# A change to a kernel

A Trainium2 kernel in raw Bass. Each change is traced through the code before it is run; then its result is given, and at the end why.

## The kernel

This version passes the check below. Parts that the changes do not touch are left out, as marked.

~~~python
from contextlib import ExitStack, contextmanager
import math
import concourse.bass as bass
from concourse import mybir
F32 = mybir.dt.float32
BF16 = mybir.dt.bfloat16
F16 = mybir.dt.float16
I32 = mybir.dt.int32
U8 = mybir.dt.uint8
ALU = mybir.AluOpType
ACT = mybir.ActivationFunctionType
AX_X = mybir.AxisListType.X
DVE_ENGINE = mybir.EngineType.DVE
ENGINES = {"SP": mybir.EngineType.SP, "ACT": mybir.EngineType.Activation}
P = 128
N, E, D = 3750, 123750, 128
REL, BASES = 32, 8
HEADS, CH = 8, 16
MUL, HID, LEN = 32, 100, 10
BLKS = -(-N // P)
# ... lines 21 to 28 left out
SB = 8
SBATCHES = -(-E // (P * SB))
EC = SB * SBATCHES
TAIL = E - (P - 1) * EC
# ... lines 33 to 39 left out
UNIT = 3
# ... lines 41 to 44 left out
PIECE = TILES // PIECES
# ... lines 46 to 63 left out
class Env:
# ... lines 65 to 71 left out
    def own_signals(self):
# ... lines 73 to 76 left out
        self.nc.clear_and_free_semaphores([self.signals.pop(n).sem for n in used])
# ... lines 78 to 82 left out
    def sb(name, shape, dt):
        return ctx.enter_context(nc.sbuf_tensor(f"{tag}_{name}", shape, dt))
    def ps(name, shape, dt):
        return ctx.enter_context(nc.psum_tensor(f"{tag}_{name}", shape, dt))
# ... lines 87 to 89 left out
def over_rows(ap, count):
    return ap.unsqueeze(1).to_broadcast([ap.shape[0], count, ap.shape[1]])
# ... lines 92 to 119 left out
        sb, ps = stage_memory(nc, ctx, "setup")
# ... lines 121 to 186 left out
def sort_edges(env, inp, dst, records, relation_layers, weights_dram, table):
    nc = env.nc
    with ExitStack() as ctx:
        sb, ps = stage_memory(nc, ctx, "sort")
        parts = {
            "recs": sb("recs", [P, EC, REC], F32),
            "lo": sb("lo", [P, EC], F16),
            "hi": sb("hi", [P, EC], F16),
# ... lines 195 to 200 left out
        lo_rows = nc.dram_tensor("lo_rows", (EC, P), F16, kind="Internal").ap()
        count_edges(env, inp, dst, records, relation_layers, weights_dram, lo_rows, parts)
        place_edges(env, records, lo_rows, table, parts)
def one_hots(dve, to, values, digits):
    wide = values.rearrange("p (q i) -> p q i", i=4).unsqueeze(2).to_broadcast(list(to.shape))
    return dve.tensor_tensor(to, wide, digits.unsqueeze(1).to_broadcast(list(to.shape)), ALU.is_equal)
def count_edges(env, inp, dst, records, layers, weights_dram, lo_rows, parts):
# ... lines 208 to 212 left out
    span = 25 * SB
# ... lines 214 to 221 left out
    with ExitStack() as ctx:
        sb, ps = stage_memory(nc, ctx, "count")
# ... lines 224 to 229 left out
        low = sb("low", [P, EC], F16)
        top = sb("top", [P, EC], F16)
        hot_low = sb("hot_low", [P, bufs, quads, half_p, 4], F16)
        hot_top = sb("hot_top", [P, bufs, quads, tops, 4], F16)
        iota_wide = sb("iota_wide", [P, half_p, 4], F16)
        above_odd = sb("above_odd", [half_p, P], F32)
        ident = sb("ident", [P, P], F16)
        lo_t = sb("lo_t", [SBATCHES, SB, P], F16)
# ... lines 238 to 248 left out
        turn_ps = ps("turn", [P, 1024], F16)
# ... lines 250 to 259 left out
        def _(sp):
            def load_attrs(piece):
                for to, name, size in ((ea_in, "edge_attr_4", 4), (len_in, "edge_attr_10", LEN)):
# ... lines 263 to 266 left out
                    left = min(piece.stop, TAIL) - piece.start
                    at = (P - 1) * EC + piece.start
                    sp.dma_start(to[P - 1:P, 0:left, :], inp[name][at:at + left, :].rearrange("(p c) k -> p c k", p=1)
                                 ).then_inc(s["attrs_loaded"], 16)
            sp.wait_ge(s["tails"], 1)
            for half in range(halves):
                for k, (frm, coeff) in enumerate(layers):
                    part = half * len(layers) + k
                    own = slice(part * BASES, (part + 1) * BASES)
                    features = slice(half * D // halves, (half + 1) * D // halves)
                    sp.dma_start(coeff_t[own, part * REL:(part + 1) * REL], coeff.rearrange("r b -> b r"),
                                 allow_slow_non_contiguous=True).then_inc(s["mix_loaded"], 16)
                    sp.dma_start(basis[own, :], frm[:, features, :].rearrange("b d f -> b (d f)")).then_inc(s["mix_loaded"], 16)
# ... lines 280 to 359 left out
        def _(pe):
# ... lines 361 to 367 left out
            for b in range(batches):
                pe.wait_ge(s["hot"], b + 1)
                for k in range(CB):
                    mm = pe.matmul(cnt[0:half_p, 0:tops], hot_low[:, b % bufs, k // 4, :, k % 4],
                                   hot_top[:, b % bufs, k // 4, :, k % 4], start=b + k == 0,
                                   stop=b == batches - 1 and k == CB - 1)
                mm.then_inc(s["counted"], 1)
                if 2 <= b < chunks + 2:
                    mix(b - 2)
                if b == 1:
                    pe.wait_ge(s["prepared"], 1)
                    for j in range(SB):
                        mm = pe.transpose(turn_ps[0:SBATCHES, j * P:(j + 1) * P], lo[:, j * SBATCHES:(j + 1) * SBATCHES], ident[:, :])
                    mm.then_inc(s["lo_turned"], 1)
            pe.wait_ge(s["above_made"], 2)
            pe.wait_ge(s["count1_ready"], 1)
            for i, weights in enumerate((env.above[0:half_p, :], above_odd[:, :])):
                pe.matmul(sums[:, 0:BLKS], weights, count1[:, i, :], start=i == 0, stop=i == 1)
            for i in range(2):
                mm = pe.matmul(sums[:, BLKS:2 * BLKS], env.ones[0:half_p, :], count1[:, i, :], start=False, stop=True,
                               skip_group_check=True)
            mm.then_inc(s["summed"], 1)
        @block.scalar
        def _(act):
            act.copy(ident[:, :], env.ident[:, :])
            act.wait_ge(s["split"], 1)
            act.copy(lo[:, :], lo_i)
            act.copy(hi[:, :], hi_i).then_inc(s["prepared"], 1)
            act.copy(recs[:, :, R_DST], dst[:, :])
            act.copy(lo_f32[:, :], lo_i).then_inc(s["prepared"], 1)
            act.wait_ge(s["lo_turned"], 1)
            act.copy(lo_t[:, :, :].rearrange("r j e -> r (j e)"), turn_ps[0:SBATCHES, :]).then_inc(s["lo_copied"], 1)
            for c in range(chunks):
                group, k = c // 2, c % 2
                act.wait_ge(s["mixed"], c + 1)
                if group >= 2 and k == 0:
                    act.wait_ge(mix_stored[group % 2], 16 * halves * (group // 2))
                act.copy(mixed[:, group % 2, k * cols:(k + 1) * cols], mix_ps[c % 4][:, :]).then_inc(s["mix_copied"], 1)
                if c == 1:
                    act.wait_ge(s["loaded"], 4 * 3 * 16)
                    act.copy(recs[:, :, R_SRC], ints["src"][:, :])
                    act.copy(recs[:, :, R_W], floats["w"][:, :])
                    act.copy(recs[:, :, R_W1], floats["w1"][:, :])
                if c in stage_after:
                    i = stage_after.index(c)
                    width = pieces[i].stop - pieces[i].start
                    act.wait_ge(s["attrs_loaded"], 6 * 16 * (i + 1))
                    act.copy(recs[:, pieces[i], R_EA:R_EA + 4], ea_in[:, 0:width, :])
                    act.copy(recs[:, pieces[i], R_LEN:R_LEN + LEN], len_in[:, 0:width, :]).then_inc(s["attrs_staged"], 1)
        @block.gpsimd
        def _(pool):
            pool.memset(above_odd[:, :], 1.0).then_inc(s["above_made"], 1)
            pool.wait_ge(s["above_made"], 1)
            pool.affine_select(out=above_odd[:, :], in_=above_odd[:, :], compare_op=ALU.is_gt, fill=0.0, base=-half_p,
                               pattern=[[1, P]], channel_multiplier=-1).then_inc(s["above_made"], 1)
            pool.memset(recs[:, :, R_START], 0.0)
            pool.memset(node_rec[:, :, :], 0.0)
            pool.memset(pad_rec[:, :, :], 0.0).then_inc(s["node_recs"], 1)
            pool.wait_ge(s["node_recs"], 1)
            pool.memset(node_rec[:, :, R_START:R_START + 1], 1.0)
            for col, mult in ((R_SRC, 1), (R_DST, 1), (R_TAB, REL)):
                pool.iota(node_rec[:, :, col], pattern=[[P * mult, BLKS]], base=0, channel_multiplier=mult,
                          allow_small_or_imprecise_dtypes=True)
            pool.memset(pad_rec[:, :, R_DST:R_DST + 1], float(N))
            pool.memset(pad_rec[:, :, R_START:R_START + 1], 1.0).then_inc(s["node_recs"], 1)
def place_edges(env, records, lo_rows, table, parts):
    nc = env.nc
    recs, lo, hi, lo_f32, node_row, node_rec, base, space = parts.values()
    row_bufs, lo_bufs = 4, 3
    weights = space[:, 0:REL * D]
    cols, piece = 512, 2048
    chunks, per_batch = REL * D // cols, 2
    made_at = 1
    halves = BLKS * REL * D // piece
    with ExitStack() as ctx:
        sb, ps = stage_memory(nc, ctx, "place")
        lo_wide = sb("lo_wide", [P, lo_bufs, SB, P], F16)
        hot_lo = sb("hot_lo", [P, 2, SB, P], F16)
        hot_lo_t = sb("hot_lo_t", [P, 2, SB, P], F16)
        earlier = sb("earlier", [P, 2, SB, P], F16)
# ... lines 448 to 454 stand in the diff
        rows = sb("rows", [P, row_bufs, SB], I32)
# ... lines 456 to 462 stand in the diff
        digits, above, lane = fixed[:, 0:P], fixed[:, P:2 * P], fixed[:, 2 * P:2 * P + 1]
        turn_ps = ps("turn", [P, 512], F32)
        s = {n: env.sig(f"place_{n}").sem for n in (
            "hot", "based", "added", "taken_copied", "owned", "rows_ready", "self_written", "x_turned", "x_ready",
            "table_made", "table_out")}
        lo_in = [env.sig(f"place_lo_in{j}").sem for j in range(lo_bufs)]
        scattered = [env.sig(f"place_scattered{j}").sem for j in range(row_bufs)]
        stored = [env.sig(f"place_stored{j}").sem for j in range(3)]
        table_rows = table.rearrange("(n h r) f -> n h (r f)", h=2, r=REL // 2)
        block = ctx.enter_context(nc.Block(no_gpsimd_drain=True))
        def table_chunks(b):
            return range(max(0, (b - made_at) * per_batch), min(BLKS * chunks, (b - made_at + 1) * per_batch))
        @block.sync
        def _(sp):
            def load_lo(b):
                if b >= lo_bufs:
                    sp.wait_ge(s["hot"], b - lo_bufs + 1)
                sp.dma_start(lo_wide[:, b % lo_bufs, :, :].rearrange("p k e -> p (k e)"),
                             lo_rows[b * SB:(b + 1) * SB, :].rearrange("k e -> (k e)").partition_broadcast(P)
                             ).then_inc(lo_in[b % lo_bufs], 16)
            def store(half):
                sp.wait_ge(s["table_out"], 4 * half + 4)
                sp.dma_start(table_rows[half // 2 * P:(half // 2 + 1) * P, half % 2, :], made[half % 3]).then_inc(stored[half % 3], 16)
            half = 0
            for b in range(SBATCHES):
                load_lo(b)
                while half < halves and 4 * half + 4 <= max(0, (b - lo_bufs - made_at) * per_batch):
                    store(half)
                    half += 1
            for last in range(half, halves):
                store(last)
            for j in range(3):
                sp.wait_ge(stored[j], 16 * len(range(j, halves, 3)))
        @block.vector
        def _(dve):
            def find_hots(b):
                j = b % 2
                now = slice(b * SB, (b + 1) * SB)
                wide = lo_wide[:, b % lo_bufs, :, :]
                dve.tensor_tensor(hot_lo[:, j, :, :], over_rows(digits, SB), over_columns(lo[:, now], P), ALU.is_equal)
                dve.tensor_tensor(hot_hi[:, j, :, :], over_rows(digits[:, 0:BLKS], SB), over_columns(hi[:, now], BLKS), ALU.is_equal)
                dve.wait_ge(lo_in[b % lo_bufs], 16 * (b // lo_bufs + 1))
                dve.tensor_tensor(hot_lo_t[:, j, :, :], wide, lane.unsqueeze(2).to_broadcast([P, SB, P]), ALU.is_equal)
                for k in range(SB):
                    op = dve.scalar_tensor_tensor(earlier[:, j, k, :], wide[:, k, :], lo_f32[:, b * SB + k:b * SB + k + 1], above,
                                                  ALU.is_equal, ALU.mult)
                op.then_inc(s["hot"], 1)
            def find_base(b):
                j, old, new = b % 2, base[:, (b + 1) % 2, :], base[:, b % 2, :]
                if b == 0:
# ... lines 513 to 521 stand in the diff
                j = b % 2
                dve.wait_ge(s["owned"], b + 1)
                dve.tensor_tensor(picked[:, :, :], own[j][:, :, 0:BLKS], hot_hi[:, j, :, :], ALU.mult)
                dve.drain()
                dve.tensor_reduce(slot[:, :], picked[:, :, :], AX_X, ALU.add)
                dve.drain()
                dve.tensor_scalar(slot_i[:, 0, :], slot[:, :], float(MIDDLE), None, ALU.add)
                dve.drain()
                if b >= row_bufs:
                    dve.wait_ge(scattered[b % row_bufs], 16 * SB * (b // row_bufs))
                slot_rows(dve, rows[:, b % row_bufs, :], *(slot_i[:, m, :] for m in range(3))).then_inc(s["rows_ready"], 1)
            dve.tensor_copy(digits, env.iota_row[:, :])
            dve.tensor_copy(above, env.above[:, :])
            dve.tensor_reduce(lane, env.below[:, :], AX_X, ALU.add)
            dve.drain()
            find_hots(0)
            for b in range(SBATCHES):
                find_base(b)
                if b:
                    pick_slots(b - 1)
                if b + 1 < SBATCHES:
                    find_hots(b + 1)
            pick_slots(SBATCHES - 1)
        @block.tensor
        def _(pe):
            def turn_x(blk):
                if blk:
                    pe.wait_ge(s["x_ready"], blk)
                pe.transpose(turn_ps[:, 0:P], env.x[:, blk, :], env.ident[:, :]).then_inc(s["x_turned"], 1)
            def make_table(n):
                blk, c = n // chunks, n % chunks
                if c == 0:
                    pe.wait_ge(s["x_ready"], blk + 1)
                if n >= 2:
                    pe.wait_ge(s["table_out"], n - 1)
                pe.matmul(out_ps[n % 2][:, :], x_t[:, blk % 2, :], weights[:, c * cols:(c + 1) * cols], start=True,
                          stop=True).then_inc(s["table_made"], 1)
                if c == 0 and blk + 1 < BLKS:
                    turn_x(blk + 1)
            turn_x(0)
            for b in range(SBATCHES):
                j = b % 2
# ... lines 564 to 585 stand in the diff
                act.wait_ge(s["x_turned"], blk + 1)
                act.copy(x_t[:, blk % 2, :], turn_ps[:, 0:P]).then_inc(s["x_ready"], 1)
            def keep_table(n):
                half, at = n // 4, n % 4 * cols
                act.wait_ge(s["table_made"], n + 1)
                if half >= 3 and n % 4 == 0:
                    act.wait_ge(stored[half % 3], 16 * (half // 3))
                act.copy(made[half % 3][:, at:at + cols], out_ps[n % 2][:, :]).then_inc(s["table_out"], 1)
                if n % chunks == 0 and n // chunks + 1 < BLKS:
# ... lines 595 to 606 stand in the diff
                m = P if b < BLKS - 1 else LAST
                pool.indirect_dma_start(records, bass.IndirectOffsetOnAxis(ap=node_row[0:m, b:b + 1], axis=0),
                                        node_rec[0:m, b, :], None).then_inc(s["self_written"], 16)
            for b in range(SBATCHES):
                pool.wait_ge(s["rows_ready"], b + 1)
                for k in range(SB):
                    pool.indirect_dma_start(records, bass.IndirectOffsetOnAxis(ap=rows[:, b % row_bufs, k:k + 1], axis=0),
                                            recs[:, b * SB + k, :], None).then_inc(scattered[b % row_bufs], 16)
            pool.wait_ge(s["self_written"], 16 * BLKS)
            for j in range(row_bufs):
                pool.wait_ge(scattered[j], 16 * SB * len(range(j, SBATCHES, row_bufs)))
class Beside:
    def memory(self, sb, ps):
        pass
    def sync(self, sp):
        pass
    def act(self, act):
        pass
    def pool_at(self, pool, t):
        pass
    LISTS_AT = -1
    def pe_first(self, pe):
        pass
    def pe_at(self, pe, t):
        pass
    def clear(self, dve, acc):
        dve.memset(acc[:, :, :], 0.0)
    def dve_at(self, dve, t):
        pass
def small_tensors(env):
    def keep(name, shape):
        return env.keep(name, shape, F32)
    env.rel_bias = keep("rel_bias", [P, 1])
    env.gcn_w = keep("gcn_w", [P, D])
    env.gcn_bias = keep("gcn_bias", [P, D])
    env.gat_w = [keep(f"gat_w{k}", [P, TABLE_WIDTH]) for k in range(2)]
    env.gat_bias1 = keep("gat_bias1", [P, 1])
    env.gat_bias2 = keep("gat_bias2", [P, D])
    env.attr = keep("attr", [P, BLKS])
    env.wy = keep("wy", [P, D])
    env.w_out = keep("w_out", [P, 4, D])
    env.fc1 = keep("fc1", [8 * LEN, 8, HID])
    env.w2 = keep("w2", [HID, D + 2 * MUL])
class ReloadAndPrepare(Beside):
    WEIGHTS_AT, X_AT, X_STEP = 140, 90, 4
    LISTS_AT = 5 * PIECES
    def __init__(self, env, inp, records, weights_dram, weights, acc):
        self.env, self.inp, self.records, self.weights_dram, self.weights, self.acc = env, inp, records, weights_dram, weights, acc
    def memory(self, sb, ps):
        env = self.env
        self.rec = self.acc[:, 1, 0:3 * PIECE * REC].rearrange("p (j q k) -> p j q k", j=3, k=REC)
        self.dst = sb("dst", [P, FIRSTS * P], F32)
        self.att = sb("att", [P, 2, 2], F32)
        self.per_head = sb("per_head", [P, 2, 2 * HEADS], F32)
        self.w_t = sb("w_t", [P, 2, P], F32)
        self.wy_in = sb("wy_in", [P, D], F32)
        self.w_in = sb("w_in", [P, 4, 4, MUL], F32)
        self.fc2_in = sb("fc2_in", [HID, 4 * MUL], F32)
        self.base_ps = ps("base", [P, 2, 256], F32)
        self.turn_ps = ps("turn", [P, 512], F32)
        self.small_ps = ps("small", [P, 512], F32)
        self.s = {n: env.sig(f"prep_{n}").sem for n in (
            "dst_ready", "based", "placed", "indexed", "weighed", "x_turned", "x_kept", "zeroed", "small_in", "big_in",
            "att_ready", "w_turned", "w_kept", "scored", "firsts")}
        self.got = [env.sig(f"prep_got{j}").sem for j in range(3)]
    def sync(self, sp):
        env, inp, s = self.env, self.inp, self.s
        rows = self.records.rearrange("(p q) k -> p q k", p=P)
        for c in range(PIECES):
            if c >= 3:
                sp.wait_ge(s["placed"], c - 2)
                sp.wait_ge(s["weighed"], c - 2)
            sp.dma_start(self.rec[:, c % 3, :, :], rows[:, c * PIECE:(c + 1) * PIECE, :]).then_inc(self.got[c % 3], 16)
            if c == 2:
                sp.dma_start(env.rel_bias[:, :], inp["L0_gnn_bias2"].rearrange("(f o) -> f o", o=1)).then_inc(s["big_in"], 16)
        sp.dma_start(self.weights[:, :, :], self.weights_dram.rearrange("r (d f) -> d r f", d=D)).then_inc(s["big_in"], 16)
        def column(name):
            return inp[name].rearrange("h (c o) -> (h c) o", o=1)
        def vectors(m):
            return slice(MUL + m, D, 3)
# ... lines 687 to 713 left out
    def act(self, act):
        env, s = self.env, self.s
        def weigh(c):
            own = slice(c * PIECE, (c + 1) * PIECE)
            act.wait_ge(self.got[c % 3], 16 * (c // 3 + 1))
            act.copy(env.w1[:, own], self.rec[:, c % 3, :, R_W1])
            act.copy(env.w[:, own], self.rec[:, c % 3, :, R_W])
            act.copy(env.start[:, own], self.rec[:, c % 3, :, R_START]).then_inc(s["weighed"], 1)
# ... lines 722 to 730 left out
        act.copy(self.w_t[:, :, :].rearrange("p k d -> p (k d)"), self.small_ps[:, 0:2 * P]).then_inc(s["w_kept"], 1)
        act.wait_ge(s["scored"], 1)
        for k in range(2):
            act.copy(env.gat_w[k][:, D:], self.small_ps[:, 256 + 32 * k:256 + 32 * k + 2 * HEADS])
# ... lines 735 to 774 left out
    def take(self, dve, c):
        env, s, rec = self.env, self.s, self.rec[:, c % 3, :, :]
        own = slice(c * PIECE, (c + 1) * PIECE)
        dve.wait_ge(self.got[c % 3], 16 * (c // 3 + 1))
        dve.tensor_copy(env.tab_idx[:, own], rec[:, :, R_TAB]).then_inc(s["indexed"], 1)
        dve.tensor_copy(self.dst[:, own], rec[:, :, R_DST]).then_inc(s["dst_ready"], 1)
        dve.tensor_copy(env.win[:, 2 + own.start:2 + own.stop], rec[0:1, :, R_DST])
        dve.tensor_copy(env.src_idx[:, own], rec[:, :, R_SRC])
        dve.wait_ge(s["based"], c + 1)
        dve.tensor_tensor(env.dst_rel[:, own], self.dst[:, own], self.base_ps[:, c % 2, 0:PIECE],
# ... lines 785 to 825 left out
def second_table(env, weights, table, hidden, bias):
# ... lines 827 to 829 left out
    with ExitStack() as ctx:
        sb, ps = stage_memory(nc, ctx, "table2")
# ... lines 832 to 840 left out
        def _(act):
# ... lines 842 to 847 left out
            with act.Fori(0, BLKS // 2) as i:
                for h in range(2):
# ... lines 850 to 852 left out
                    for c in range(0, chunks, 2):
                        act.wait_ge(s["made"], blk * chunks + (2 * chunks + c + 1))
                        act.copy(row[:, h, c * cols:(c + 1) * cols], out_ps[c % 4][:, :]).then_inc(s["out_act"], 1)
# ... lines 856 to 910 left out
class RowByRow:
# ... lines 912 to 914 left out
    def __init__(self, env, tag, kind, first, count, idx, table, sb, numbers):
# ... lines 916 to 920 left out
        lane = 32 * list(ENGINES).index(kind)
# ... lines 922 to 957 left out
def sum_over_slots(env, tag, idx, table, weight, acc, aside, degree=False, beside=None, banks=BANKS, stream=0):
# ... lines 959 to 962 left out
    with ExitStack() as ctx:
        sb, ps = stage_memory(nc, ctx, tag)
# ... lines 965 to 971 left out
        names = ("hot_ready", "multiplied", "added")
# ... lines 973 to 1006 left out
        def _(dve):
# ... lines 1008 to 1019 left out
            dve.drain().then_inc(s["added"], banks)
            for t in range(HOTS - 1):
                build(t)
            for g in groups:
                starts = window_starts(env, g)
                for t in tiles(g):
# ... lines 1026 to 1028 left out
                    dve.wait_ge(s["added"], v["added"](t + banks))
                    window = acc[:, :, bass.ds(starts[t % SLOT_BUFS], P)]
                    dve.tensor_tensor(window, window, sums[t % banks][:, 0:parts * P].rearrange("p (a n) -> p a n", a=parts),
                                      ALU.add).then_inc(s["added"], 1)
# ... lines 1033 to 1037 left out
        def _(pe):
            beside.pe_first(pe)
            for t in range(USED):
# ... lines 1041 to 1049 left out
                pe.wait_ge(s["added"], v["added"](t + 1))
# ... lines 1051 to 1056 left out
        for n, count in (("hot_ready", USED), ("multiplied", USED), ("added", USED + banks)):
# ... lines 1058 to 1062 left out
def find_spread(dve, env, own):
    (even_mean, even_m2), (odd_mean, odd_m2) = ((env.stats[:, own, k + 1], env.stats[:, own, k + 2]) for k in (0, 3))
    dve.tensor_tensor(env.spread[:, own], even_mean, odd_mean, ALU.subtract)
    dve.tensor_tensor(env.mean[:, own], even_mean, odd_mean, ALU.add)
    dve.tensor_tensor(env.rstd[:, own], even_m2, odd_m2, ALU.add)
    dve.drain()
    dve.scalar_tensor_tensor(env.spread[:, own], env.spread[:, own], 0.25, env.spread[:, own], ALU.mult, ALU.mult)
    dve.drain()
    return dve.scalar_tensor_tensor(env.rstd[:, own], env.rstd[:, own], 1.0 / D, env.spread[:, own], ALU.mult, ALU.add)
def find_shift(dve, env, own):
    dve.reciprocal(env.rstd[:, own], env.rstd[:, own])
    dve.drain()
    return dve.scalar_tensor_tensor(env.shift[:, own], env.mean[:, own], -0.5, env.rstd[:, own], ALU.mult, ALU.mult)
# ... lines 1076 to 1089 left out
def finish_layer(env, tag, how, table, weights=None, width=None, scale=None):
    nc = env.nc
    with ExitStack() as ctx:
        sb, ps = stage_memory(nc, ctx, tag)
# ... lines 1094 to 1099 left out
        s = {n: env.sig(f"{tag}_{n}").sem for n in (
            "made", "freed", "measured", "rooted", "shifted", "normed", "normed_last", "turned", "kept", "applied", "taken", "taken_dve", "stored")}
# ... lines 1102 to 1111 left out
        def wait_taken(eng, u):
            if u in taken_by_dve:
                eng.wait_ge(s["taken_dve"], taken_by_dve.index(u) + 1)
            else:
                eng.wait_ge(s["taken"], taken_by_act.index(u) + 1)
# ... lines 1117 to 1200 left out
        def _(act):
# ... lines 1202 to 1207 left out
            def keep(u):
# ... lines 1209 to 1211 left out
                act.copy(x_t[:, u % 2, :], turn[u % 2][:, 0:UNIT * P]).then_inc(s["kept"], 1)
            def root(g):
                act.wait_ge(s["measured"], g + 1)
                own = pair_blocks(g)
                act.activation(env.rstd[:, own], env.rstd[:, own], ACT.Sqrt, bias=env.eps[:, 0:1]).then_inc(s["rooted"], 1)
            def take(u):
                act.wait_ge(s["applied"], u + 1)
                to, frm = out_rows(u)
                if scale is None:
                    act.copy(to, frm).then_inc(s["taken"], 1)
# ... lines 1222 to 1224 left out
                last.then_inc(s["taken"], 1)
# ... lines 1226 to 1238 left out
        def _(sp):
            count = 0
            for g in range(PAIRS):
                last = g == PAIRS - 1
                for part in ((2 * g,), (2 * g + 1,)) if last else ((2 * g, 2 * g + 1),):
                    own, u = slice(part[0] * UNIT, (part[-1] + 1) * UNIT), part[-1]
# ... lines 1245 to 1254 left out
                    sp.dma_start(table.rearrange("(b p) f -> p b f", p=P)[:, own, :], frm[:, own, :]).then_inc(s["stored"], 16)
# ... lines 1256 to 1277 left out
class GraphSum(Beside):
# ... lines 1279 to 1297 left out
    def act(self, act):
        for q in self.quads():
            cols = slice(q * 512, min(NPAD, q * 512 + 512))
            act.wait_ge(self.s["x_turned"], q + 1)
            act.copy(self.acc[:, 0, cols], self.turn_ps[:, 0:cols.stop - cols.start]).then_inc(self.s["x_kept"], 1)
        for g in range(GRPS):
            act.wait_ge(self.s["kept"], g + 1)
            act.copy(self.wide[:, :, :], over_columns(self.env.start[:, g * SLOT_BUFS:(g + 1) * SLOT_BUFS], HEADS)).then_inc(self.s["wide"], 1)
    def clear(self, dve, acc):
# ... lines 1307 to 1320 left out
        dve.tensor_tensor(x, x, over_rows(self.env.gcn_bias[:, :], BLKS), ALU.add)
# ... lines 1322 to 1335 left out
    def dve_at(self, dve, t):
# ... lines 1337 to 1347 left out
        if t == self.CROSSING_AT - 8:
# ... lines 1349 to 1352 left out
            dve.tensor_tensor(self.by_tile[:, 0:TILES].rearrange("p (g k) -> p g k", k=SLOT_BUFS),
                              over_columns(self.row_crossed[:, :], SLOT_BUFS), over_rows(self.env.tile_mask[:, :], GRPS),
# ... lines 1355 to 1391 left out
def attend(env, tag, table, flags, first_dst, acc, added_to_x=None):
    nc = env.nc
    width = D + 2 * HEADS
    with ExitStack() as ctx:
        sb, ps = stage_memory(nc, ctx, tag)
# ... lines 1397 to 1424 left out
        names = ("arrived", "scores_staged", "turned", "kept", "ends_ready", "folded", "chained", "spread", "shifted",
                 "exped", "p_turned", "p_ready", "wide_ready", "dist_ready", "hot_ready", "scaled_ready", "multiplied", "added")
# ... lines 1427 to 1457 left out
        def _(act):
            def take_scores(g, f, turn):
# ... lines 1460 to 1464 left out
                act.copy(scores[:, f, 0, four, :], rows[:, bufs, D:D + HEADS])
                act.copy(scores[:, f, 1, four, :], rows[:, bufs, D + HEADS:width]).then_inc(s["scores_staged"], 1)
            def stage_resets(g):
                act.copy(next_reset[:, :], flags["reset"][:, bass.ds(g * P + 1, P)])
# ... lines 1469 to 1474 left out
            def keep_numerators(g, f):
                act.wait_ge(s["p_turned"], g + v["p_turned"](1))
                act.copy(p_col[:, :], p_ps[f][:, 0:P])
                act.copy(factor[:, f, :], factor_ps).then_inc(s["p_ready"], 1)
                act.wait_ge(s["p_ready"], g + v["p_ready"](1))
                for turn in turns_of(g):
                    act.copy(p_wide[:, f, 4 * turn:4 * turn + 4, :].rearrange("p k (h c) -> p (k h) c", c=CH),
# ... lines 1482 to 1522 left out
        def _(dve):
# ... lines 1524 to 1569 left out
            if added_to_x is not None:
                x = env.x[:, 0:BLKS, :]
                dve.tensor_tensor(x, x, over_rows(added_to_x, BLKS), ALU.add)
# ... lines 1573 to 1576 left out
            dve.drain().then_inc(s["added"], 1)
            dve.wait_ge(firsts["gathered"].sem, firsts["gathered"].at(16 * FIRSTS))
            for j in range(FIRSTS):
                last = dve.tensor_tensor(first_wide[:, j, :, :], over_rows(first_rows[:, j, D + HEADS:width], SLOT_BUFS),
# ... lines 1581 to 1587 left out
            def add(tile, buf, start):
                dve.wait_ge(s["multiplied"], tile + v["multiplied"](held - 1))
                dve.wait_ge(s["added"], tile + v["added"](1))
# ... lines 1591 to 1595 left out
                dve.tensor_tensor(others, others, bank[:, :, 1:P], ALU.add).then_inc(s["added"], 1)
# ... lines 1597 to 1616 left out
        def _(pe):
# ... lines 1618 to 1646 left out
            def group(g, f, last=False):
                next_f = (f + 1) % PHASES
                pe.wait_ge(s["p_ready"], g + v["p_ready"](1))
                for k in range(tiles_of(g)):
# ... lines 1651 to 1665 left out
                    pe.wait_ge(s["added"], tile + v["added"](1))
# ... lines 1667 to 1676 left out
        for n, count in (("arrived", USED), ("scores_staged", turns), ("turned", USED_GRPS + PHASES), ("kept", USED_GRPS + 1),
# ... lines 1678 to 1680 left out
                         ("scaled_ready", USED), ("multiplied", USED + held), ("added", USED + 3)):
# ... lines 1682 to 1688 left out
        mm = pe.matmul(to[:, b * HEADS:(b + 1) * HEADS], acc[:, 1, b * P:(b + 1) * P], env.ident[:, 0:P:CH], start=True, stop=True)
# ... lines 1690 to 1694 left out
def between_attentions(env, acc, table):
# ... lines 1696 to 1698 left out
    with ExitStack() as ctx:
        sb, ps = stage_memory(nc, ctx, "between")
# ... lines 1701 to 1708 left out
        s = {n: env.sig(f"between_{n}").sem for n in ("picked", "inverted", "widened", "spread", "divided", "hidden", "applied", "taken", "stored")}
# ... lines 1710 to 1713 left out
        def _(pe):
# ... lines 1715 to 1722 left out
            def apply(u):
                pe.wait_ge(s["hidden"], u + 1)
                if u >= 4:
                    pe.wait_ge(s["taken"], u - 3)
# ... lines 1727 to 1738 left out
        def _(dve):
            def take(u):
                dve.wait_ge(s["applied"], u + 1)
                dve.tensor_copy(*out_rows(u)).then_inc(s["taken"], 1)
# ... lines 1743 to 1755 left out
        def _(act):
            def widen(u):
                if u >= 3:
                    act.wait_ge(s["spread"], u - 2)
                own = inverse[:, u * UNIT * HEADS:(u + 1) * UNIT * HEADS]
                act.copy(wide[:, u % 3, :, :], over_columns(own, CH)).then_inc(s["widened"], 1)
# ... lines 1762 to 1772 left out
        def _(sp):
            for g in range(PAIRS):
                own = slice(2 * g * UNIT, 2 * (g + 1) * UNIT)
                sp.wait_ge(s["taken"], 2 * g + 2)
                sp.dma_start(table.rearrange("(b p) f -> p b f", p=P)[:, own, :], rows[:, own, :]).then_inc(s["stored"], 16)
# ... lines 1778 to 1802 left out
    def sb(name, shape, dt=F32):
        return ctx.enter_context(env.nc.sbuf_tensor(f"flags_{name}", shape, dt))
# ... lines 1805 to 1814 left out
def convolve(env, tag, table, records, fc1, w2, acc):
# ... lines 1816 to 1819 left out
    with ExitStack() as ctx:
        sb, ps = stage_memory(nc, ctx, tag)
# ... lines 1822 to 1835 left out
        names = ("loaded", "loaded_second", "loaded_third", "arrived", "tail_zeroed", "lens_staged", "lens_turned", "lens_ready", "hidden_made",
                 "hidden_ready", "w_made", "dist_ready", "hot_ready", "hot_dve", "rows_ready", "message_ready", "multiplied", "added")
# ... lines 1838 to 1863 left out
        def _(act):
            def stage_lens(octet, u):
                act.copy(lens[:, u, :, :], rec[:, bass.ds(octet * 8, 8), R_LEN:REC]).then_inc(s["lens_staged"], 1)
            def keep_lens(octet, u):
                act.wait_ge(s["lens_turned"], octet + 1)
                act.copy(lens_t[:, u, :], lens_ps[0:8 * LEN, u * P:(u + 1) * P]).then_inc(s["lens_ready"], 1)
# ... lines 1870 to 1906 left out
        def _(dve):
# ... lines 1908 to 1916 left out
            dve.drain().then_inc(s["added"], 2)
            dve.wait_ge(s["loaded"], 16)
            def add(tile, k, start):
                dve.wait_ge(s["multiplied"], tile + (SLOT_BUFS - 1))
                dve.wait_ge(s["added"], tile + 2)
                window = acc[:, :, bass.ds(start, P)]
                dve.tensor_tensor(window, window, sums[(k - 2) % 4][:, 0:3 * P].rearrange("p (a n) -> p a n", a=3),
                                  ALU.add).then_inc(s["added"], 1)
            def group(g, count):
                starts = window_starts(env, g, late=2)
                for k in range(count):
# ... lines 1928 to 1932 left out
                    w_parts = over_rows(w[:, D:D + 2 * MUL], 3).rearrange("p m (i u) -> p m i u", i=2)
# ... lines 1934 to 1946 left out
        def _(pe):
# ... lines 1948 to 1968 left out
            def group(g, count):
                for k in range(count):
# ... lines 1971 to 1988 left out
                    pe.wait_ge(s["added"], tile + 1)
# ... lines 1990 to 1999 left out
def finish_tensor_layer(env, acc, out):
    nc = env.nc
    with ExitStack() as ctx:
        sb, ps = stage_memory(nc, ctx, "tpout")
# ... lines 2004 to 2056 left out
        def _(act):
            def keep(u):
# ... lines 2059 to 2061 left out
                act.copy(x_t[:, u % 4, :], turn[u % 2][:, 0:UNIT * P]).then_inc(s["kept"], 1)
# ... lines 2063 to 2068 left out
            def root(g):
                act.wait_ge(s["measured"], g + 1)
                own = pair_blocks(g)
                act.activation(env.rstd[:, own], env.rstd[:, own], ACT.Sqrt, bias=env.eps[:, 0:1]).then_inc(s["rooted"], 1)
# ... lines 2073 to 2155 left out
~~~

## The check

Each version is built for the chip and then run in the instruction-level simulator with its race detector on. The run must end, and the outputs must be finite and agree with the reference within bounds. A version can fail by a data race, a semaphore race, a deadlock, NaN or inf, wrong values, a read of memory that it has not written, or a refusal by the build. The simulator fills memory that was never written with NaN and refuses most reads of bytes that still belong to an earlier tile. The race detector takes semaphore waits and drains, with what follows from them, as order. Queue order serves between TensorE's matmuls and transposes, except in the row-tile case below; on another engine it does not order a compute instruction's write after an earlier compute instruction's read, whatever the distance. It also counts as data races, when nothing orders them, two engines on one PSUM bank and 32-partition quadrant, reads included; two matmuls from different row tiles of one tiling mode into one bank and quadrant; and two Pool instructions in which different Q7 cores both read or both write the same 16 partitions, the cores being counted from each operand's start partition. A wait on an engine's compute instruction covers its earlier compute instructions. Most reads of SBUF or PSUM bytes last written under another tensor's name are refused, padding included.

## Change 1, to the kernel above

~~~diff
--- before.py
+++ after.py
@@ -448,7 +448,7 @@
         hot_hi = sb("hot_hi", [P, 2, SB, BLKS], F16)
         high = sb("high", [P, 2, BLKS], F16)
         low = sb("low", [P, 2, BLKS], F16)
-        taken_in = sb("taken_in", [P, 2, BLKS], F16)
+        taken_in = sb("taken_in", [P, 2, SB, BLKS], F16)
         picked = sb("picked", [P, SB, BLKS], F32)
         slot = sb("slot", [P, SB], F32)
         slot_i = sb("slot_i", [P, 3, SB], I32)
@@ -456,7 +456,7 @@
         x_t = sb("x_t", [P, 2, P], F32)
         extra = sb("extra", [P, piece], F32)
         made = [space[:, REL * D:REL * D + piece], space[:, REL * D + piece:], extra[:, :]]
-        taken = [ps(f"taken{j}", [P, 512], F32) for j in range(2)]
+        taken = [ps(f"taken{j}", [P, SB, 64], F32) for j in range(2)]
         own = [ps(f"own{j}", [P, SB, 64], F32) for j in range(2)]
         out_ps = [ps(f"out{j}", [P, cols], F32) for j in range(2)]
         fixed = ps("fixed", [P, 512], F32)
@@ -513,9 +513,9 @@
                     dve.tensor_copy(new, old)
                     dve.tensor_copy(high[:, j, :], old)
                 else:
-                    dve.wait_ge(s["added"], b * SB)
-                    dve.tensor_tensor(new, taken[1 - j][:, 0:BLKS], old, ALU.add)
-                    dve.tensor_tensor(high[:, j, :], taken[1 - j][:, 0:BLKS], old, ALU.add)
+                    dve.wait_ge(s["taken_copied"], b)
+                    dve.tensor_tensor(new, taken_in[:, 1 - j, SB - 1, :], old, ALU.add)
+                    dve.tensor_tensor(high[:, j, :], taken_in[:, 1 - j, SB - 1, :], old, ALU.add)
                 dve.drain()
                 dve.tensor_tensor(low[:, j, :], new, high[:, j, :], ALU.subtract).then_inc(s["based"], 1)
             def pick_slots(b):
@@ -564,22 +564,26 @@
                 left = list(table_chunks(b))
                 pe.wait_ge(s["hot"], b + 1)
                 for k in range(SB):
+                    mm = pe.matmul(taken[j][:, k:SB, 0:BLKS], hot_lo[:, j, k, :], over_rows(hot_hi[:, j, k, :], SB - k),
+                                   start=k == 0, stop=True, skip_group_check=True)
+                mm.then_inc(s["added"], 1)
+                for k in range(SB):
                     pe.matmul(own[j][:, k, 0:BLKS], earlier[:, j, k, :], hot_hi[:, j, k, :], start=k == 0, stop=True,
                               skip_group_check=True)
-                    if k:
-                        pe.wait_ge(s["taken_copied"], b * (SB - 1) + k)
-                        pe.matmul(own[j][:, k, 0:BLKS], hot_lo_t[:, j, k, :], taken_in[:, k % 2, :], start=False, stop=True,
-                                  skip_group_check=True)
-                    pe.matmul(taken[j][:, 0:BLKS], hot_lo[:, j, k, :], hot_hi[:, j, k, :], start=k == 0, stop=True,
-                              skip_group_check=True).then_inc(s["added"], 1)
-                    if left and k in (2, 5):
-                        make_table(left.pop(0))
+                if left:
+                    make_table(left.pop(0))
+                pe.wait_ge(s["taken_copied"], b + 1)
+                for k in range(1, SB):
+                    pe.matmul(own[j][:, k, 0:BLKS], hot_lo_t[:, j, k, :], taken_in[:, j, k - 1, :], start=False, stop=True,
+                              skip_group_check=True)
                 pe.wait_ge(s["based"], b + 1)
                 for k in range(SB):
                     for digit in (high, low):
                         mm = pe.matmul(own[j][:, k, 0:BLKS], hot_lo_t[:, j, k, :], digit[:, j, :], start=False, stop=True,
                                        skip_group_check=True)
                 mm.then_inc(s["owned"], 1)
+                if left:
+                    make_table(left.pop(0))
         @block.scalar
         def _(act):
             def keep_x(blk):
@@ -595,12 +599,10 @@
                     keep_x(n // chunks + 1)
             keep_x(0)
             for b in range(SBATCHES):
-                left = list(table_chunks(b))
-                for k in range(1, SB):
-                    act.wait_ge(s["added"], b * SB + k)
-                    act.copy(taken_in[:, k % 2, :], taken[b % 2][:, 0:BLKS]).then_inc(s["taken_copied"], 1)
-                    if left and k in (3, 6):
-                        keep_table(left.pop(0))
+                act.wait_ge(s["added"], b + 1)
+                act.copy(taken_in[:, b % 2, :, :], taken[b % 2][:, :, 0:BLKS]).then_inc(s["taken_copied"], 1)
+                for n in table_chunks(b):
+                    keep_table(n)
         @block.gpsimd
         def _(pool):
             for b in range(BLKS):
~~~

### Trace

1. The hunks in order.
   - `taken_in` grows from `[P, 2, BLKS]` to `[P, 2, SB, BLKS]` F16.
   - `taken` becomes `[P, SB, 64]` F32, two PSUM tensors.
   - `find_base` waits `taken_copied >= b` instead of `added >= b*SB`, and reads `taken_in[:, 1-j, SB-1, :]` instead of PSUM.
   - The PE loop writes `taken[j][:, k:SB, 0:BLKS]` from a broadcast `hot_hi`, with one `added` per batch. It then runs all `earlier` products, one table chunk, a wait on `taken_copied`, the `taken_in` products, the base products and the second chunk.
   - ACT makes one copy per batch, then runs `keep_table` for the batch's chunks.

2. Sizes. BLKS = ceil(3750/128) = 30, SB = 8, SBATCHES = ceil(123750/1024) = 121. `taken` is 8·64·4 = 2048 bytes, one bank as before. The banks are taken 2, own 2, out 2, fixed 1, turn 1 = 8. `taken_in` goes from 120 to 960 bytes per partition. That growth is small, and the total cannot be formed because REC and some tensors are left out.

3. Operands of the new matmul. At k=0 the output is `[P, 8, 30]` at step 64, 240 columns in one bank. The moving operand is `over_rows(hot_hi[:, j, k, :], 8)`, shape `[P, 8, 30]` with a zero step. At k=3 both are `[P, 5, 30]`, and at k=7 both are `[P, 1, 30]`. The stationary operand is 128 columns of F16. Every count is below 512 and the partitions come from dim 0, so the operands are legal.

4. Do the accumulate bits give prefix sums? k=0 has `start=True`. By the Trainium skill's PSUM page it clears the bank's bits, then overwrites and sets all 240 addressed columns. k=1..7 have `start=False` over subsets of those columns and therefore add. Slot m ends as the sum over k = 0..m. The old code used the sum of 0..k-1 for row k; the new one reads `taken_in[:, j, k-1, :]`, which is the same value. Row 7 is the batch total, which `find_base` needs. Counts are at most 1024, exact in F16.

5. Does the reordered `own` group still hold? k=0 of the `earlier` loop clears the bank, and k=1..7 find clear bits in disjoint columns and overwrite. The later products for k=1..7, and the high and low products for k=0..7, come after on the same queue with `start=False`, so they add. No second `start=True` touches that bank within the batch.

6. First trips.
   - b=0: PE waits `hot >= 1`, runs eight matmuls, `added` = 1. ACT copies `[P, 8, 30]` into slot 0, `taken_copied` = 1. PE passes its wait for 1. `based` = 1 comes from `find_base(0)`, which waits for none of this. `owned` = 1.
   - b=1: `find_base(1)` waits `taken_copied >= 1` and reads slot 1-1 = 0, the copy of batch 0. PE waits `hot >= 2`, set by `find_hots(1)` in DVE trip 0.

   Columns 30..63 of `taken` are never read, and the copy fills all of `taken_in`'s slot before either reader.

7. Can ACT overwrite `taken_in` while DVE or PE still reads it? The copy of batch 7 writes slot 1, last used for batch 5.
   - The DVE reader is `find_base(6)`. ACT waits `added >= 8`, signalled by PE after its wait `hot >= 8`, which `find_hots(7)` signals in DVE trip 6, after `find_base(6)`. The chain closes.
   - The PE reader is the batch 5 `own` products, earlier on the queue than the matmul that brings `added` to 8. Matmuls complete in program order, so this closes too.

8. Can PE overwrite `taken[j]` under ACT's read? Batch 7 writes `taken[1]`, last read by the copy of batch 5. PE waited `taken_copied >= 6` in batch 5. Closed. DVE no longer touches `taken`, so only PE and ACT meet there.

9. WAR on the other buffers.
   - `own[j]` of batch b was read by `pick_slots(b-2)`, which DVE runs before `find_hots(b)`; PE waits `hot >= b+1`.
   - The hot buffers rewritten by `find_hots(b+1)` were used in batch b-1. `pick_slots(b-1)` waits `owned >= b` first, and `owned` sits on the last of that batch's place matmuls, after every PE reader of the buffers; DVE's own read of `hot_hi` in `pick_slots(b-1)` is followed by `dve.drain()`.
   - `high` and `low` of batch b-2 are covered by `owned >= b-1` in trip b-1.

10. DVE neighbours. Both operands of the new adds are in SBUF and start at partition 0, so the two-quadrant hazard does not arise. F16 plus F32 is computed in fp32, so `new` and `high` keep their values. `old` came from `find_base(b-1)`, whose `drain()` follows that write. Closed.

11. Table chunks. `table_chunks(b)` is empty at b=0, (0, 1) at b=1, (12, 13) at b=7 and (238, 239) at b=120. It is always a pair for b >= 1, so both `if left` sites drain the list, and all 240 = 30·8 chunks are made.

12. Can the new placing deadlock? At b=7 PE signals `added`, then `make_table(12)` waits `table_out >= 11`, chunks through 10. Chunk 10 is kept by ACT in batch 6 and was made early in PE batch 6. `make_table(13)` waits for 12, which needs chunk 11, made at the end of PE batch 6. ACT copies batch 7 before `keep_table(12)`, so PE's wait `taken_copied >= 8` does not need chunks 12 and 13. `keep_table(13)` waits for a matmul at the end of PE batch 7, which needs `based >= 8`, hence the copy of batch 6, and `taken_copied >= 8`, which ACT has given by then. No cycle.

13. Does the x turning close? Block starts are even chunks, hence the first of a pair. `make_table(8)` at b=5 waits `x_ready >= 2`, given after `keep_table(0)` in batch 1. `turn_x(2)` follows and waits for the same value, and `keep_table(8)` then meets `x_turned >= 3`.

14. Stores. `keep_table(12)` in batch 7 waits `stored[0] >= 16`. SP issues `store(0)` at b=6, since 4 <= (6-3-1)·2 = 4, after `load_lo(6)` waits `hot >= 4`. In general chunk 4h comes in batch 2h+1, and its store is issued at SP trip 2h, after `hot >= 2h-2`. The store's own wait, at most 2(b-4) chunks, ends with ACT batch b-4, whose `lo` data are already loaded. It closes.

15. Semaphores. `added` rises only on PE to 121, and `taken_copied` only on ACT to 121. ACT waits `added` up to 121, PE waits `taken_copied` to 121 and DVE to 120. No old multiple of SB remains in the printed waits on them. The clear after the block uses helpers that are left out; each name has one incrementing engine, as before.

16. Weighing. The riskiest new access is ACT's whole-slot write of `taken_in`, now also read by DVE. It is closed by `find_base(b)` standing before `find_hots(b+1)`, with `pe.wait_ge(s["hot"], b + 1)` ahead of the `added` increment. Values, bits, banks and queue cycles all close, so the forecast is a pass. What is left is how the builder treats the zero-step moving operand.

Verdict before the run: it passes the check (chance of passing: 92 in 100).

### Result

The version passed the check. It also gave the right result on a Trainium2 chip.

## Why change 1 passed

A near version failed with a data race:

~~~text
PsumBankConflict: PSUM bank conflict (core 0): Activation READ(place_taken0) and the earlier DVE READ(place_taken0) both use PSUM bank 0, partitions 0-31, and nothing orders them: the earlier instruction is DVE instruction #106 and engine Activation is only synchronized with DVE instructions through #91.
Prior Instruction I-1850 : DVE TensorTensor wait:S[place_added_1]>=1 out=[dt.float32@sort_base_set+30:[[60, 128], [1, 30]]] in=[dt.float32@place_taken0_set+448:[[512, 128], [1, 30]], dt.float32@sort_base_set:[[60, 128], [1, 30]]] op=AluOpType.add 
[cut]
~~~

From that version to this one:

~~~diff
--- before.py
+++ after.py
@@ -449,5 +449,5 @@
         high = sb("high", [P, 2, BLKS], F16)
         low = sb("low", [P, 2, BLKS], F16)
-        taken_in = sb("taken_in", [P, 2, SB - 1, BLKS], F16)
+        taken_in = sb("taken_in", [P, 2, SB, BLKS], F16)
         picked = sb("picked", [P, SB, BLKS], F32)
         slot = sb("slot", [P, SB], F32)
@@ -514,7 +514,7 @@
                     dve.tensor_copy(high[:, j, :], old)
                 else:
-                    dve.wait_ge(s["added"], b)
-                    dve.tensor_tensor(new, taken[1 - j][:, SB - 1, 0:BLKS], old, ALU.add)
-                    dve.tensor_tensor(high[:, j, :], taken[1 - j][:, SB - 1, 0:BLKS], old, ALU.add)
+                    dve.wait_ge(s["taken_copied"], b)
+                    dve.tensor_tensor(new, taken_in[:, 1 - j, SB - 1, :], old, ALU.add)
+                    dve.tensor_tensor(high[:, j, :], taken_in[:, 1 - j, SB - 1, :], old, ALU.add)
                 dve.drain()
                 dve.tensor_tensor(low[:, j, :], new, high[:, j, :], ALU.subtract).then_inc(s["based"], 1)
@@ -601,5 +601,5 @@
             for b in range(SBATCHES):
                 act.wait_ge(s["added"], b + 1)
-                act.copy(taken_in[:, b % 2, :, :], taken[b % 2][:, 0:SB - 1, 0:BLKS]).then_inc(s["taken_copied"], 1)
+                act.copy(taken_in[:, b % 2, :, :], taken[b % 2][:, :, 0:BLKS]).then_inc(s["taken_copied"], 1)
                 for n in table_chunks(b):
                     keep_table(n)
~~~

The sharpest risk was two readers in one `taken` bank. Each batch now gives one `added` increment, so ACT's `act.wait_ge(s["added"], b + 1)` and a DVE wait on the same value open together.

The near version did this. `find_base(1)` waited `added` >= 1 and read `taken[0]` at row `SB - 1`, which is the message's `place_taken0_set+448` (7·64). ACT's copy of batch 0 waited for the same 1; it is the likely partner, since the copy of batch 2 needs `hot` >= 3, which DVE signals after `find_base(1)`. The rule is in the message and on the skill's PSUM page: reads by two engines in one bank and quadrant conflict.

Here DVE takes the total from `taken_in[:, 1 - j, SB - 1, :]` after `dve.wait_ge(s["taken_copied"], b)`, so only PE and ACT touch `taken`. ACT must therefore copy all `SB` rows.

The kernel before the change let DVE read `taken`, but there the eighth matmul of a batch followed PE's wait for ACT's seventh copy, so `added` >= b·SB implied that ACT had finished.

Slot reuse also holds. ACT's copy of batch b+1 needs PE's `pe.wait_ge(s["hot"], b + 2)`, signalled by `find_hots(b + 1)` after `find_base(b)` on DVE.

The trace in hindsight. Step 8 decided it: "DVE no longer touches `taken`, so only PE and ACT meet there". Steps 6 and 7 add that the copied total is written before DVE reads it and kept until DVE has read it.



The pass and the chip's right result settle the doubt of step 16: the builder took the zero-step moving operand, and the nested sums came out right. Step 2 could not form the SBUF total, because sizes are left out, and step 15 rested on left-out clearing helpers; the build and the race check raised nothing on either.

To carry over. When per-step handshakes on a PSUM tile are merged into one signal per batch, check whether two engines that wait on that signal both read the bank. The dropped handshake may have been what ordered the two reads.
